# A change to a kernel

A Trainium2 kernel in raw Bass for eight cores. Each change is traced through the code before it is run; then its result is given, and at the end why.

## The inputs

From the reference program:

~~~python
kernel_name = 'mk_seq_postln_d1_jaxref_4096_8fc910'
def setup_inputs(seed: int = 0):
    np.random.seed(seed)
    _w = jnp.asarray
    def _L0_attn_setup():
        import jax, jax.numpy as jnp
        import numpy as np
        import math
        D_MODEL = 2048
        D_STATE = 16
        EXPAND = 2
        D_INNER = D_MODEL * EXPAND
        DT_RANK = math.ceil(D_MODEL / 16)
        BATCH, SEQ_LEN = (2, 512)
        key = jax.random.key(seed)
        ks = jax.random.split(key, 6)
        x = jax.random.normal(ks[0], (BATCH, SEQ_LEN, D_INNER), dtype=jnp.float32)
        A_log = jnp.log(jax.random.uniform(ks[1], (D_INNER, D_STATE), minval=0.5, maxval=16.0, dtype=jnp.float32))
        D = jnp.ones((D_INNER,), dtype=jnp.float32)
        x_proj_w = 0.02 * jax.random.normal(ks[2], (DT_RANK + 2 * D_STATE, D_INNER), dtype=jnp.float32)
        dt_init_std = DT_RANK ** (-0.5)
        dt_proj_w = jax.random.uniform(ks[3], (D_INNER, DT_RANK), minval=-dt_init_std, maxval=dt_init_std, dtype=jnp.float32)
        dt = jnp.exp(jax.random.uniform(ks[4], (D_INNER,), dtype=jnp.float32) * (math.log(0.1) - math.log(0.001)) + math.log(0.001))
        dt = jnp.clip(dt, 0.0001, None)
        dt_proj_b = dt + jnp.log(-jnp.expm1(-dt))
        return {'x': x, 'A_log': A_log, 'D': D, 'x_proj_w': x_proj_w, 'dt_proj_w': dt_proj_w, 'dt_proj_b': dt_proj_b}
    _L0_attn_in = _L0_attn_setup()
    def _L0_ffn_setup():
        import jax, jax.numpy as jnp
        import numpy as np
        QMAX = 127.0
        key = jax.random.key(seed)
        k1, k2 = jax.random.split(key)
        input_act = jax.random.normal(k1, (4, 2048, 4096), dtype=jnp.float32)
        weight = jax.random.normal(k2, (4096, 4096), dtype=jnp.float32) * 0.02
        return {'input_act': input_act, 'weight': weight}
    _L0_ffn_in = _L0_ffn_setup()
    _d = {
        "L0_attn_x": _L0_attn_in["x"],
        "L0_attn_A_log": _L0_attn_in["A_log"],
        "L0_attn_D": _L0_attn_in["D"],
        "L0_attn_x_proj_w": _L0_attn_in["x_proj_w"],
        "L0_attn_dt_proj_w": _L0_attn_in["dt_proj_w"],
        "L0_attn_dt_proj_b": _L0_attn_in["dt_proj_b"],
        "L0_ffn_weight": _L0_ffn_in["weight"],
    }
    _x0 = _d["L0_attn_x"]
    _d["L0_attn_x"] = jax.random.normal(jax.random.fold_in(jax.random.key(seed), 1), (4, 2048, 4096), dtype=_x0.dtype)
    del _x0
    return _d
~~~

## The kernel

This version passes the check below. Parts that the changes do not touch are left out, as marked.

~~~python
from contextlib import ExitStack
import numpy as np
import concourse.bass as bass
import concourse.mybir as mybir
from concourse.bass_utils import run_bass_kernel_spmd
F32 = mybir.dt.float32
BF16 = mybir.dt.bfloat16
F16 = mybir.dt.float16
AF = mybir.ActivationFunctionType
OP = mybir.AluOpType
AX = mybir.AxisListType
MAGIC = 1536.0
EPS = 1e-5
def _build(D, P, L, N, R):
    assert D == 4096 and P == 1024 and L == 1024 and N == 16 and R == 128
    T = P + L
    NT = D // 128
    G = NT * N
    NC8 = L // 128
    XP = R + 2 * N
    NB = D // 128
    NJ = D // 512
    nc = bass.Bass("TRN2", target_bir_lowering=False)
    def dram_in(name, shape, dt=F32):
        return nc.dram_tensor(name, shape, dt, kind="ExternalInput").ap()
    xT = dram_in("xT", [D, T])
    x_own = dram_in("x_own", [L, D])
    alog_in = dram_in("alog", [128, NT * N])
    dvec_in = dram_in("dvec", [128, NT])
    dtb_in = dram_in("dtb", [128, NT])
    xpw_in = dram_in("xpw", [128, NT * XP])
    dtw_in = dram_in("dtw", [R, D])
    W_in = dram_in("W", [D, D])
    identb_in = dram_in("identb", [128, 128], BF16)
    identh_in = dram_in("identh", [128, 128], F16)
    identf_in = dram_in("identf", [128, 128])
    out_hbm = nc.dram_tensor("out", [L, D], F32, kind="ExternalOutput").ap()
    c_hbm = nc.dram_tensor("c_st", [4, L], BF16).ap()
    yT_hbm = nc.dram_tensor("yT_st", [L, D], BF16).ap()
    r_hbm = nc.dram_tensor("r_st", [L, D], F32).ap()
    es = ExitStack()
    with es:
        def sem(name):
            return es.enter_context(nc.semaphore(name))
        l_small, l_xw, l_dw = sem("l_small"), sem("l_xw"), sem("l_dw")
        l_x = [sem(f"l_x{k}") for k in range(4)]
        l_w = [sem(f"l_w{k}") for k in range(5)]
        l_h = [sem(f"l_h{k}") for k in range(6)]
        l_u, l_up = sem("l_u"), sem("l_up")
        l_cst, l_C = sem("l_cst"), sem("l_C")
        l_xp, l_xo = sem("l_xp"), sem("l_xo")
        l_yst = [sem(f"l_yst{k}") for k in range(2)]
        l_xe = [sem(f"l_xe{k}") for k in range(2)]
        l_ye = sem("l_ye")
        l_W = [sem(f"l_W{k}") for k in range(2)]
        l_dch = [sem(f"l_dch{k}") for k in range(4)]
        l_rst = [sem(f"l_rst{k}") for k in range(4)]
        l_rl = [sem(f"l_rl{k}") for k in range(3)]
        l_out = [sem(f"l_out{k}") for k in range(3)]
        p_xproj, p_bt = sem("p_xproj"), sem("p_bt")
        p_dtp, p_c, p_P, p_O, p_y = sem("p_dtp"), sem("p_c"), sem("p_P"), sem("p_O"), sem("p_y")
        p_T, p_F, p_w = sem("p_T"), sem("p_F"), sem("p_w")
        v_xw, v_xc, v_A, v_bc, v_dtin = sem("v_xw"), sem("v_xc"), sem("v_A"), sem("v_bc"), sem("v_dtin")
        v_BT, v_dg, v_dD = sem("v_BT"), sem("v_dg"), sem("v_dD")
        v_R, v_c, v_P, v_O, v_w = sem("v_R"), sem("v_c"), sem("v_P"), sem("v_O"), sem("v_w")
        v_z, v_nm, v_am, v_qs = sem("v_z"), sem("v_nm"), sem("v_am"), sem("v_qs")
        v_wam, v_wqs, v_ev = sem("v_wam"), sem("v_wqs"), sem("v_ev")
        v_tiny = sem("v_tiny")
        v_asc, v_fo, v_r = sem("v_asc"), sem("v_fo"), sem("v_r")
        v_var, v_n = sem("v_var"), sem("v_n")
        a_A, a_xc, a_dtin = sem("a_A"), sem("a_xc"), sem("a_dtin")
        a_exp, a_ln = sem("a_exp"), sem("a_ln")
        a_E, a_dA, a_y = sem("a_E"), sem("a_dA"), sem("a_y")
        a_ssq, a_rs, a_q = sem("a_ssq"), sem("a_rs"), sem("a_q")
        a_wr = sem("a_wr")
        a_wq, a_ev, a_sq, a_fr = sem("a_wq"), sem("a_ev"), sem("a_sq"), sem("a_fr")
        g_dw, g_up, g_uo, g_x, g_w = sem("g_dw"), sem("g_up"), sem("g_uo"), sem("g_x"), sem("g_w")
        g_c = sem("g_c")
        g_d, g_eps, g_xm, g_dd = sem("g_d"), sem("g_eps"), sem("g_xm"), sem("g_dd")
        def sb(stack, name, cols, dt=F32, parts=128):
            return stack.enter_context(nc.sbuf_tensor(name, [parts, cols], dt))
        def pst(stack, name, cols, dt=F32):
            return stack.enter_context(nc.psum_tensor(name, [128, cols], dt))
        identb = sb(es, "identb_sb", 128, BF16)
        identh = sb(es, "identh_sb", 128, F16)
        identf = sb(es, "identf_sb", 128)
# ... lines 87 to 100 left out
        rssq = sb(es, "rssq", NC8 * NJ)
        fst = sb(es, "fst", NC8 * 8)
        esAD = ExitStack()
        dtin = sb(esAD, "dtin", T, BF16)
        dtw16 = sb(esAD, "dtw16", D, BF16)
        A_sb = sb(esAD, "A_sb", G)
        dtb = sb(esAD, "dtb_sb", NT)
        dvec = sb(esAD, "dvec_sb", NT)
        esX = ExitStack()
        alog = sb(esX, "alog_sb", G)
        xwf = sb(esX, "xwf", NT * XP)
        xw16 = sb(esX, "xw16", NT * XP, BF16)
        dwf = sb(esX, "dwf", D)
        xld = [sb(esX, f"xld{k}", T) for k in range(4)]
        xb = [sb(esX, f"xb{k}", T, BF16) for k in range(4)]
        ps_dtin = pst(esX, "ps_dtin", T)
        ps_bc = pst(esX, "ps_bc", T)
        esX.close()
        esD = ExitStack()
        BT = sb(esD, "BT", 2 * NC8 * 32, BF16)
        ones = sb(esD, "ones", 16, BF16)
        tot = [sb(esD, f"tot{k}", 1) for k in range(2)]
        carry = sb(esD, "carry", 2 * N)
        carryZ = sb(esD, "carryZ", 2 * 4)
        dD = [sb(esD, f"dD{k}", 128, BF16) for k in range(2)]
        xp = sb(esD, "xp", P)
        ebuf = sb(esD, "ebuf", 1024)
        dtp = [sb(esD, f"dtp{k}", P) for k in range(2)]
        up = [sb(esD, f"up{k}", P, BF16) for k in range(2)]
        upT = [sb(esD, f"upT{k}", P, BF16) for k in range(2)]
        Er = [sb(esD, f"Er{k}", P, BF16) for k in range(3)]
        Ez = [sb(esD, f"Ez{k}", P, BF16) for k in range(2)]
        wr = [sb(esD, f"wr{k}", P, BF16) for k in range(4)]
        wT = [sb(esD, f"wT{k}", P, BF16) for k in range(5)]
        diagB = sb(esD, "diagB", N * NC8 * 128, BF16)
        diagC = sb(esD, "diagC", N * NC8 * 128, BF16)
        xo = sb(esD, "xo", L)
        dto = [sb(esD, f"dto{k}", L) for k in range(3)]
        uo = sb(esD, "uo", L, BF16)
        Crep = sb(esD, "Crep", 4 * L, BF16)
        gz = [sb(esD, f"gz{k}", L, BF16) for k in range(2)]
        uT = [sb(esD, f"uT{k}", L, BF16) for k in range(2)]
        x16 = [sb(esD, f"x16{k}", L, BF16) for k in range(2)]
        dAr = [sb(esD, f"dAr{k}", L, BF16) for k in range(4)]
        hr = [sb(esD, f"hr{k}", L, BF16) for k in range(5)]
        hT = [sb(esD, f"hT{k}", L, BF16) for k in range(6)]
        yTs = sb(esD, "yTs", 2 * L, BF16)
        yT16 = [yTs[:, k * L : (k + 1) * L] for k in range(2)]
        bcS = yTs[0:32, :]
        ps_I = [pst(esD, f"ps_I{k}", L) for k in range(2)]
        ps_y = pst(esD, "ps_y", L)
        ps_dt = pst(esD, "ps_dt", 512)
        ps_c = pst(esD, "ps_c", 512)
        esD.close()
        esAD.close()
        esF = ExitStack()
        qb2 = sb(esF, "qb2", 2 * D, F16)
        qb = [qb2[:, k * D : (k + 1) * D] for k in range(2)]
# ... lines 159 to 175 left out
        LQ = len(units)
        units += [(NJ - 2, tt) for tt in range(4)] + [(NJ - 1, tt) for tt in range(4)]
        units += [(jg, tt) for tt in range(4, NC8) for jg in (NJ - 2, NJ - 1)]
        NQ = len(units)
        SQ = LQ + 4
        last_q = [units.index((NJ - 1, tt)) for tt in range(NC8)]
        stats_at = {last_q[tt] + 1: tt for tt in range(NC8)}
        norm_at = {last_q[tt] + 2: tt for tt in range(NC8)}
        PL = N + 7
        PZ = PL - 3
        ZN = (2, 6, 10, 14)
        def is_z(k):
            return k % N in ZN
        def nz(k):
            return 4 * (k // N) + sum(1 for z in ZN if z < k % N)
        def nx(k):
            return k - nz(k)
        turned, n_h = [0] * 6, []
        for k in range(G):
            turned[k % 6] += not is_z(k)
            n_h.append(turned[k % 6])
        items, slot_items = [("P", p) for p in range(PZ) if is_z(p)], {}
        for k in range(G):
            here = ([("P", k + PZ)] if k + PZ < G and is_z(k + PZ) else []) + [("O", k)]
            slot_items[k] = here
            items += here
        place = {it: k for k, it in enumerate(items)}
        mm_at, exp_at, ln_at = {}, {}, {}
        for i in range(2, NT):
            for c in range(4):
                mm_at[(i - 2) * N + 2 * c - 3] = (i, c)
                exp_at[(i - 2) * N + 2 * c - 2] = (i, c)
            for half in range(2):
                ln_at[(i - 2) * N + 4 * half + 1] = (i, half)
        diag_order = [("P", z) for z in ZN]
        for k in range(N):
            diag_order += [("B", k)] if k in ZN else [("B", k), ("C", k)]
        diag_at = {it: k for k, it in enumerate(diag_order)}
        y_at, c_at = {}, {}
        for p in range(PL - 4, G):
            if not is_z(p):
                c_at.setdefault(p - PL + 4 + (p % N == 0), []).append(p)
        for k in range(G):
            y_at.setdefault(k - k % N + max(k % N + 3, 5 + (k % N) // 2), []).append(k)
        def sE(tt):
            return (2, 4)[tt] if tt < 2 else tt + 4
        def sW(b):
            return (0, 1, 3, 5)[b] if b < 4 else b + 8
        def kE(tt, grp):
            return 4 * sE(tt) + grp
        def kW(b, grp):
            return 4 * sW(b) + grp
        blk = es.enter_context(nc.Block())
        @blk.sync
        def _(sp):
            sp.dma_start(out=xwf[:], in_=xpw_in[:]).then_inc(l_xw, 16)
            sp.dma_start(out=alog[:], in_=alog_in[:]).then_inc(l_small, 16)
            sp.dma_start(out=dtb[:], in_=dtb_in[:]).then_inc(l_small, 16)
            sp.dma_start(out=dvec[:], in_=dvec_in[:]).then_inc(l_small, 16)
            sp.dma_start(out=identb[:], in_=identb_in[:]).then_inc(l_small, 16)
            sp.dma_start(out=identh[:], in_=identh_in[:]).then_inc(l_small, 16)
            sp.dma_start(out=identf[:], in_=identf_in[:]).then_inc(l_small, 16)
            for i in range(NT):
                k = i % 4
                if i >= 4:
                    if i % 2 == 0:
                        sp.wait_ge(v_xc, (i - 4) // 2 + 1)
                    else:
                        sp.wait_ge(a_xc, (i - 4) // 2 + 1)
                sp.dma_start(out=xld[k][:], in_=xT[i * 128 : (i + 1) * 128, :]).then_inc(l_x[k], 16)
                if i == 3:
                    sp.dma_start(out=dwf[:], in_=dtw_in[:]).then_inc(l_dw, 16)
            sp.wait_ge(v_bc, 1)
            for k, z in enumerate(ZN):
                sp.dma_start(out=c_hbm[k : k + 1, :], in_=bcS[N + z : N + z + 1, P:T]).then_inc(l_cst, 16)
            sp.wait_ge(p_xproj, NT)
            sp.wait_ge(g_dw, 1)
            def load_xp(i):
                if i >= 1:
                    sp.wait_ge(g_up, i)
                sp.dma_start(out=xp[:], in_=xT[i * 128 : (i + 1) * 128, 0:P]).then_inc(l_xp, 16)
            def load_xo(i):
                if i >= 1:
                    sp.wait_ge(g_x, i)
                sp.dma_start(out=xo[:], in_=xT[i * 128 : (i + 1) * 128, P:T]).then_inc(l_xo, 16)
            load_xp(0)
            load_xo(0)
            sp.wait_ge(l_cst, 64)
            sp.dma_start(out=Crep[:], in_=bass.AP(c_hbm.tensor, 0, [[0, 128], [1, 4 * L]])).then_inc(l_C, 16)
            def by_piece(t):
                return t[:].rearrange("p (c d) -> p c d", d=128)
            def turn_u(i):
                sp.wait_ge(g_uo, i + 1)
                if i >= 2:
                    sp.wait_ge(p_O, N * (i - 1))
                sp.dma_start(out=by_piece(uT[i % 2]), in_=uo[:], transpose=True).then_inc(l_u, 16)
            def turn_up(i):
                sp.wait_ge(g_up, i + 1)
                if i >= 2:
                    sp.wait_ge(p_P, 4 * (i - 1))
                sp.dma_start(out=by_piece(upT[i % 2]), in_=up[i % 2][:], transpose=True).then_inc(l_up, 16)
            def turn_w(p):
                k = nx(p)
                if p < PL:
                    sp.wait_ge(v_w, k + 1)
                else:
                    sp.wait_ge(g_w, k + 1 - nx(PL))
                if k >= 5:
                    sp.wait_ge(p_c, k - 4)
                sp.dma_start(out=by_piece(wT[k % 5]), in_=wr[k % 4][:], transpose=True).then_inc(l_w[k % 5], 16)
            def turn_h(g):
                sp.wait_ge(v_O, g + 1)
                if g >= 6:
                    sp.wait_ge(p_y, g - 5)
                sp.dma_start(out=by_piece(hT[g % 6]), in_=hr[g % 5][:], transpose=True).then_inc(l_h[g % 6], 16)
            def store_y(i):
                sp.wait_ge(a_y, i + 1)
                sp.dma_start(
                    out=bass.AP(yT_hbm.tensor, i * 128, [[D, 128], [128 * D, NC8], [1, 128]]),
                    in_=yT16[i % 2],
                ).then_inc(l_yst[i % 2], 16)
            def load_early(k, c):
                cols = slice(c * D // 4, (c + 1) * D // 4)
                if k < 2:
                    sp.dma_start(out=Wn[k][:, cols], in_=W_in[k * 128 : (k + 1) * 128, cols]).then_inc(l_W[k], 16)
                else:
                    sp.dma_start(out=xe[0][:, cols], in_=x_own[0:128, cols]).then_inc(l_xe[0], 16)
            load_xp(1)
            turn_up(0)
            turn_u(0)
            for p in range(PL):
                if not is_z(p):
                    turn_w(p)
                if p == 8:
# ... lines 310 to 312 left out
            for g in range(G):
                i, n = divmod(g, N)
                if not is_z(g):
                    turn_h(g)
                if g + PL < G and not is_z(g + PL):
                    turn_w(g + PL)
                if n == 5 and i + 2 < NT:
                    turn_up(i + 2)
                if n == 5 and i >= 1:
                    store_y(i - 1)
                if n == 8 and i + 1 < NT:
                    turn_u(i + 1)
                if n == 4 and i + 3 < NT:
                    load_xp(i + 3)
                if n == 9 and i + 2 < NT:
                    load_xo(i + 2)
                if g == G - 18:
# ... lines 330 to 338 left out
            def load_x(tt):
                if tt >= 2:
                    sp.wait_ge(a_q, tt - 1)
                sp.dma_start(out=xe[tt % 2], in_=x_own[tt * 128 : (tt + 1) * 128, :]).then_inc(l_xe[tt % 2], 16)
            def load_y(tt):
                if tt >= 1:
                    sp.wait_ge(v_z, tt)
                sp.dma_start(out=ye[:], in_=yT_hbm[tt * 128 : (tt + 1) * 128, :]).then_inc(l_ye, 16)
            def load_r(tt):
                n = NJ - 1 if tt < 4 else NJ - 2
                q = units.index((n - 1, tt))
                sp.wait_ge(l_rst[q % 4], 16 * (q // 4 + 1))
                if tt < 2:
                    sp.wait_ge(a_wq, NB)
                elif tt == 2:
                    sp.wait_ge(p_T, 4 * (NC8 + NB))
                else:
                    sp.wait_ge(l_out[tt % 3], 16 * (tt // 3))
                sp.dma_start(out=rl[tt % 3][:, 0 : n * 512],
                             in_=r_hbm[tt * 128 : (tt + 1) * 128, 0 : n * 512]).then_inc(l_rl[tt % 3], 16)
# ... lines 359 to 371 left out
            def store_r(q):
                jg, tt = units[q]
                sp.wait_ge(v_r, q + 1)
                sp.dma_start(out=r_hbm[tt * 128 : (tt + 1) * 128, jg * 512 : (jg + 1) * 512],
                             in_=dch[q % 4][:]).then_inc(l_rst[q % 4], 16)
# ... lines 377 to 394 left out
            for q in range(1, NQ):
# ... lines 396 to 399 left out
                if q == SQ - 1:
                    for tt in range(3):
                        load_r(tt)
                if q - 2 in norm_at and norm_at[q - 2] + 3 < NC8:
                    load_r(norm_at[q - 2] + 3)
            for tt in range(5, NC8):
# ... lines 406 to 410 left out
        def _(pe):
            pe.wait_ge(v_xw, 1)
            for i in range(NT):
                if i % 2 == 0:
                    pe.wait_ge(v_xc, i // 2 + 1)
                else:
                    pe.wait_ge(a_xc, i // 2 + 1)
                for c in range(T // 512):
# ... lines 419 to 427 left out
            for c in range(2 * NC8):
                mm = pe.matmul(ps_bt[:, c * 32 : (c + 1) * 32], bcS[:, c * 128 : (c + 1) * 128],
                               identb[0:32, 0:32], is_transpose=True, start=True, stop=True)
            mm.then_inc(p_bt, 1)
            def dt_proj(i, c):
                if i == 0 and c == 0:
                    pe.wait_ge(v_dtin, 1)
                    pe.wait_ge(a_dtin, 1)
                    pe.wait_ge(g_dw, 1)
                if 4 * i + c > 0:
                    pe.wait_ge(a_exp, 4 * i + c)
                pe.matmul(ps_dt[:], dtw16[:, i * 128 : (i + 1) * 128], dtin[:, c * 512 : (c + 1) * 512],
                          start=True, stop=True).then_inc(p_dtp, 1)
            def last_state(p):
                i, n = divmod(p, N)
                if p == 0:
                    pe.wait_ge(v_BT, 1)
                if n == 0 and i >= 1:
                    pe.wait_ge(v_c, i)
                k = nx(p)
                pe.wait_ge(l_w[k % 5], 16 * (k // 5 + 1))
                o = (i % 2) * N + n
                for c in range(NC8):
                    mm = pe.matmul(ps_c[:, o : o + 1], wT[k % 5][:, c * 128 : (c + 1) * 128],
                                   BT[:, c * 32 + n : c * 32 + n + 1], start=(c == 0), stop=(c == NC8 - 1))
                mm.then_inc(p_c, 1)
            def free_I(it):
                k = place[it]
                if k >= 2:
                    kind, b = items[k - 2]
                    if kind == "P":
                        pe.wait_ge(v_P, nz(b) + 1)
                    else:
                        pe.wait_ge(v_O, b + 1)
                return ps_I[k % 2]
            def prefix_input(p):
                i, n = divmod(p, N)
                pe.wait_ge(l_up, 16 * (i + 1))
                if i == 0:
                    pe.wait_ge(v_dg, diag_at[("P", n)] + 1)
                ps = free_I(("P", p))
                for c in range(NC8):
                    o = (n * NC8 + c) * 128
                    mm = pe.matmul(ps[:, c * 128 : (c + 1) * 128], upT[i % 2][:, c * 128 : (c + 1) * 128],
                                   diagC[:, o : o + 128], start=True, stop=True)
                mm.then_inc(p_P, 1)
            def scan_input(g):
                i, n = divmod(g, N)
                if n == 0:
                    pe.wait_ge(l_u, 16 * (i + 1))
                if i == 0:
                    pe.wait_ge(v_dg, diag_at[("B", n)] + 1)
                ps = free_I(("O", g))
                for c in range(NC8):
                    o = (n * NC8 + c) * 128
                    mm = pe.matmul(ps[:, c * 128 : (c + 1) * 128], uT[i % 2][:, c * 128 : (c + 1) * 128],
                                   diagB[:, o : o + 128], start=True, stop=True)
                mm.then_inc(p_O, 1)
            def fill(it):
                kind, k = it
                if kind == "P":
                    prefix_input(k)
                else:
                    scan_input(k)
            def sum_states(g):
                i, n = divmod(g, N)
                if n == 0:
                    if i >= 1:
                        pe.wait_ge(a_y, i)
                    pe.wait_ge(g_x, i + 1)
                    pe.wait_ge(v_dD, i + 1)
                    for c in range(NC8):
                        pe.matmul(ps_y[:, c * 128 : (c + 1) * 128], x16[i % 2][:, c * 128 : (c + 1) * 128],
                                  dD[i % 2][:], start=(c % 4 == 0), stop=False)
                if is_z(g):
                    pe.wait_ge(g_c, nz(g) + 1)
                    for c in range(NC8):
                        mm = pe.matmul(ps_y[:, c * 128 : (c + 1) * 128], gz[nz(g) % 2][:, c * 128 : (c + 1) * 128],
                                       identb[:], start=False, stop=(n == N - 1 and c % 4 == 3))
                    mm.then_inc(p_y, 1)
                else:
                    if i == 0:
                        pe.wait_ge(v_dg, diag_at[("C", n)] + 1)
                    pe.wait_ge(l_h[g % 6], 16 * n_h[g])
                    for c in range(NC8):
                        o = (n * NC8 + c) * 128
                        mm = pe.matmul(ps_y[:, c * 128 : (c + 1) * 128], diagC[:, o : o + 128],
                                       hT[g % 6][:, c * 128 : (c + 1) * 128], start=False,
                                       stop=(n == N - 1 and c % 4 == 3))
                    mm.then_inc(p_y, 1)
            for c in range(4):
                dt_proj(0, c)
            for c in range(4):
                dt_proj(1, c)
            ahead = items[: place[("O", 0)] + 1]
            fill(ahead[0])
            fill(ahead[1])
            ahead = ahead[2:]
            for p in range(PL - 4):
                if not is_z(p):
                    last_state(p)
                elif ahead:
                    fill(ahead.pop(0))
            for it in ahead:
                fill(it)
# ... lines 533 to 544 left out
            def free_T(k):
                if k >= 2:
                    if k % 2 == 0:
                        pe.wait_ge(v_ev, k // 2)
                    else:
                        pe.wait_ge(a_ev, k // 2)
            def transpose_q(tt, grp):
                k = kE(tt, grp)
                if grp == 0:
                    pe.wait_ge(a_q, tt + 1)
                free_T(k)
                for c in range(8):
                    o = (grp * 8 + c) * 128
                    mm = pe.matmul(ps_T[k % 2][:, c * 128 : (c + 1) * 128], qb[sE(tt) % 2][:, o : o + 128], identh[:],
                                   is_transpose=True, start=True, stop=True)
                mm.then_inc(p_T, 1)
            def transpose_W(b, grp):
                k = kW(b, grp)
                if grp == 0:
                    pe.wait_ge(a_wq, b + 1)
                free_T(k)
                for c in range(8):
                    o = (grp * 8 + c) * 128
                    mm = pe.matmul(ps_T[k % 2][:, c * 128 : (c + 1) * 128], qb[sW(b) % 2][:, o : o + 128], identh[:],
                                   is_transpose=True, start=True, stop=True)
                mm.then_inc(p_T, 1)
            def ffn(jg, tt, half=None):
                q = units.index((jg, tt))
                if jg == 0:
                    n = 2 * (max(sW(3), sE(tt)) + 1)
                    pe.wait_ge(v_ev, n)
                    pe.wait_ge(a_ev, n)
                elif tt == 0:
                    pe.wait_ge(v_ev, 24 + 8 * jg)
                    pe.wait_ge(a_ev, 24 + 8 * jg)
                if q >= 5:
                    pe.wait_ge(v_fo, q - 4)
                kts = range(NT) if half is None else range(half * NT // 2, (half + 1) * NT // 2)
                for kt in kts:
                    mm = pe.matmul(ps_F[q % 5][:], xqT[:, kt * L + tt * 128 : kt * L + (tt + 1) * 128],
# ... lines 585 to 587 left out
            def spread_scale(jg):
                pe.wait_ge(v_wqs, 4 * jg + 4)
                if jg >= 1:
                    pe.wait_ge(a_wr, jg)
                for c in range(4):
                    b = 4 * jg + c
                    mm = pe.matmul(ps_W[:, c * 128 : (c + 1) * 128], wsc[:, b : b + 1].to_broadcast([128, 128]),
                                   identf[:], is_transpose=True, start=True, stop=True)
                mm.then_inc(p_w, 1)
            def turn_x(tt):
                for grp in range(4):
                    transpose_q(tt, grp)
            def turn_W(b):
                for grp in range(4):
                    transpose_W(b, grp)
# ... lines 603 to 646 left out
        def _(act):
# ... lines 648 to 651 left out
            for i in range(1, NT, 2):
                act.wait_ge(l_x[i % 4], 16 * (i // 4 + 1))
                if i >= 4:
                    act.wait_ge(p_xproj, i - 3)
                act.activation(xb[i % 4][:], xld[i % 4][:], AF.Copy).then_inc(a_xc, 1)
            act.wait_ge(p_xproj, NT)
            act.activation(dtin[:, 0:1024], ps_dtin[:, 0:1024], AF.Copy).then_inc(a_dtin, 1)
            def exp_dt(i, c):
                act.wait_ge(p_dtp, 4 * i + c + 1)
                if c % 2 == 0 and 2 * i + c // 2 > 0:
                    act.wait_ge(a_ln, 2 * i + c // 2)
                act.activation(ebuf[:, (c % 2) * 512 : (c % 2 + 1) * 512], ps_dt[:], AF.Exp,
                               bias=dtb[:, i : i + 1]).then_inc(a_exp, 1)
            def ln_dt(i, half):
                act.wait_ge(a_exp, 4 * i + 2 * half + 2)
                if half == 0:
# ... lines 668 to 671 left out
                    act.activation(dtp[i % 2][:], ebuf[:], AF.Ln, bias=1.0,
                                   accum_out=tot[i % 2][:]).then_inc(a_ln, 1)
                else:
                    if i >= 3:
                        act.wait_ge(a_dA, N * (i - 2))
                        act.wait_ge(g_uo, i - 2)
                    act.activation(dto[i % 3][:], ebuf[:], AF.Ln, bias=1.0).then_inc(a_ln, 1)
            def prepare(i):
                exp_dt(i, 0)
                exp_dt(i, 1)
                ln_dt(i, 0)
                exp_dt(i, 2)
                exp_dt(i, 3)
                ln_dt(i, 1)
            def decay_prefix(p):
                i, n = divmod(p, N)
                if n == 0:
                    act.wait_ge(v_R, i + 1)
                if is_z(p):
                    dst = Ez[nz(p) % 2]
                    if nz(p) >= 2:
                        act.wait_ge(v_P, nz(p) - 1)
                else:
                    k = nx(p)
                    dst = Er[k % 3]
                    if k >= 3:
                        if k - 3 < nx(PL):
                            act.wait_ge(v_w, k - 2)
                        else:
                            act.wait_ge(g_w, k - 2 - nx(PL))
                act.activation(dst[:], dtp[i % 2][:], AF.Exp,
                               scale=A_sb[:, p : p + 1]).then_inc(a_E, 1)
            def decay_own(g):
                i, n = divmod(g, N)
                if n == 0:
                    act.wait_ge(a_ln, 2 * i + 2)
                if g >= 4:
                    act.wait_ge(v_O, g - 3)
                act.activation(dAr[g % 4][:], dto[i % 3][:], AF.Exp,
                               scale=A_sb[:, g : g + 1]).then_inc(a_dA, 1)
            def evac_y(i):
                act.wait_ge(p_y, N * (i + 1))
                if i >= 2:
                    act.wait_ge(l_yst[i % 2], 16 * (i // 2))
                act.activation(yT16[i % 2], ps_y[:], AF.Copy).then_inc(a_y, 1)
            act.wait_ge(v_dtin, 1)
            act.wait_ge(g_dw, 1)
            act.wait_ge(v_A, 1)
            prepare(0)
            for p in range(5):
                decay_prefix(p)
            prepare(1)
            for p in range(5, PL):
                decay_prefix(p)
            decay_own(0)
            decay_own(1)
            decay_own(2)
            exp_dt(*exp_at[-2])
            for g in range(G):
                i, n = divmod(g, N)
                if g + PL < G:
                    decay_prefix(g + PL)
                if g + 3 < G:
                    decay_own(g + 3)
                if i >= 1 and n == 3:
                    evac_y(i - 1)
                if g in exp_at:
                    exp_dt(*exp_at[g])
                if g in ln_at:
                    ln_dt(*ln_at[g])
            evac_y(NT - 1)
            def row_scale(tt):
                act.wait_ge(g_d, tt + 1)
                if sE(tt) >= 2:
                    act.wait_ge(p_T, 4 * (sE(tt) - 1))
                act.activation(qb[sE(tt) % 2][:].bitcast(BF16), xe[tt % 2], AF.Square,
                               accum_out=dssq[:, tt : tt + 1]).then_inc(a_ssq, 1)
                act.wait_ge(a_ssq, tt + 1)
                act.activation(dlnv[:, tt : tt + 1], dssq[:, tt : tt + 1], AF.Ln, scale=1.0 / D,
                               bias=eps_sb[:]).then_inc(a_rs, 1)
                act.wait_ge(a_rs, 2 * tt + 1)
                act.activation(drstd[:, tt : tt + 1], dlnv[:, tt : tt + 1], AF.Exp, scale=-0.5).then_inc(a_rs, 1)
            def quant_x(tt):
                act.wait_ge(v_qs, tt + 1)
                act.activation(qb[sE(tt) % 2][:], xe[tt % 2], AF.Copy, scale=dqs[:, tt : tt + 1],
                               bias=MAGIC).then_inc(a_q, 1)
            def load_W(b):
                act.wait_ge(a_wq, b - 1)
                act.dma_start(out=Wn[b % 2][:], in_=W_in[b * 128 : (b + 1) * 128, :]).then_inc(l_W[b % 2], 16)
            def quant_W(b):
                act.wait_ge(v_wqs, b + 1)
                if sW(b) >= 2:
                    act.wait_ge(p_T, 4 * (sW(b) - 1))
                act.activation(qb[sW(b) % 2][:], Wn[b % 2][:], AF.Copy, scale=wqs[:, b : b + 1],
                               bias=MAGIC).then_inc(a_wq, 1)
                if b + 2 < NB and b not in (1, 2, 3):
                    load_W(b + 2)
            def evac_q(tt, grp):
                k = kE(tt, grp)
                act.wait_ge(p_T, k + 1)
                dst = bass.AP(xqT, grp * 8 * L + tt * 128, [[NT * L, 128], [L, 8], [1, 128]])
                act.activation(dst, ps_T[k % 2][:].rearrange("p (a b) -> p a b", b=128), AF.Copy,
                               bias=-MAGIC).then_inc(a_ev, 1)
            def evac_W(b, grp):
                k = kW(b, grp)
                act.wait_ge(p_T, k + 1)
                if b >= 4 and b < 8:
                    act.wait_ge(a_q, NC8)
                dst = bass.AP(slab[(b // 4) % 2], grp * 8 * 512 + (b % 4) * 128, [[NT * 512, 128], [512, 8], [1, 128]])
                act.activation(dst, ps_T[k % 2][:].rearrange("p (a b) -> p a b", b=128), AF.Copy,
                               bias=-MAGIC).then_inc(a_ev, 1)
            def scale_rows(jg):
                act.wait_ge(p_w, jg + 1)
                if jg >= 2:
                    act.wait_ge(v_fo, NC8 * (jg - 1))
                act.activation(wscR[jg % 2][:], ps_W[:], AF.Copy).then_inc(a_wr, 1)
            def square_r(q):
                jg, tt = units[q]
                act.wait_ge(v_r, q + 1)
                if q >= 2:
                    act.wait_ge(a_sq, q - 1)
                src = dch[q % 4][:] if q < SQ else rl[tt % 3][:, jg * 512 : (jg + 1) * 512]
                o = jg * NC8 + tt
                act.activation(sqj[q % 2][:], src, AF.Square, accum_out=rssq[:, o : o + 1]).then_inc(a_sq, 1)
            def final_scale(tt):
                f = tt * 8
                act.wait_ge(v_var, tt + 1)
                act.activation(fst[:, f + 4 : f + 5], fst[:, f + 3 : f + 4], AF.Ln, bias=eps_sb[:]).then_inc(a_fr, 1)
                act.wait_ge(a_fr, 2 * tt + 1)
                act.activation(fst[:, f + 5 : f + 6], fst[:, f + 4 : f + 5], AF.Exp, scale=-0.5).then_inc(a_fr, 1)
            def store_out(tt):
                act.wait_ge(v_n, tt + 1)
                act.dma_start(out=out_hbm[tt * 128 : (tt + 1) * 128, :], in_=rl[tt % 3]).then_inc(l_out[tt % 3], 16)
# ... lines 805 to 879 left out
        def _(v):
            tiny = [0]
            def step(ins):
                ins.then_inc(v_tiny, 1)
                tiny[0] += 1
                v.wait_ge(v_tiny, tiny[0])
# ... lines 886 to 900 left out
            v.memset(ones[:], 1.0)
            v.tensor_copy(BT[:], ps_c[:].bitcast(BF16)[:, 0:512]).then_inc(v_BT, 1)
            def reverse_sum(i):
                v.wait_ge(a_ln, 2 * i + 1)
                v.wait_ge(g_up, i + 1)
                nc.vector.tensor_tensor_scan(dtp[i % 2][:], bass.AP(ones, 0, [[16, 128], [0, P]]), dtp[i % 2][:], tot[i % 2][:],
                                             OP.mult, OP.subtract).then_inc(v_R, 1)
            def diagonals(it):
                kind, n = it
                k = n if kind == "P" else NC8 * 32 + n if kind == "B" else NC8 * 32 + N + n
                dst = diagB if kind == "B" else diagC
                eye = bass.AP(identb, 0, [[128, 128], [0, NC8], [1, 128]])
                col = bass.AP(BT, k, [[2 * NC8 * 32, 128], [32, NC8], [0, 128]])
                v.tensor_tensor(dst[:, n * L : (n + 1) * L].rearrange("p (c t) -> p c t", t=128), eye, col,
                                OP.mult).then_inc(v_dg, 1)
            def weigh_first(p):
                i, n = divmod(p, N)
                k = nx(p)
                v.wait_ge(a_E, p + 1)
                if n == 0:
                    v.wait_ge(g_up, i + 1)
                if k >= 4:
                    v.wait_ge(l_w[(k - 4) % 5], 16 * ((k - 4) // 5 + 1))
                v.tensor_tensor(wr[k % 4][:], Er[k % 3][:], up[i % 2][:], OP.mult).then_inc(v_w, 1)
            def last_state_z(p):
                i, n = divmod(p, N)
                o = (i % 2) * 4 + ZN.index(n)
                v.wait_ge(a_E, p + 1)
                v.wait_ge(p_P, nz(p) + 1)
                if i >= 2:
                    v.wait_ge(v_O, N * (i - 2) + n + 1)
                E = Ez[nz(p) % 2]
                nc.vector.scalar_tensor_tensor(E[:], E[:], 1.0, ps_I[place[("P", p)] % 2][:],
                                               OP.mult, OP.mult, accum_out=carryZ[:, o : o + 1]).then_inc(v_P, 1)
            def diag_D(i):
                if i >= 2:
                    v.wait_ge(p_y, N * (i - 2) + 1)
                v.tensor_scalar_mul(dD[i % 2][:], identb[:], dvec[:, i : i + 1]).then_inc(v_dD, 1)
            def take_carry(i):
                v.wait_ge(p_c, nx(N * (i + 1)))
                if i >= 2:
                    v.wait_ge(v_O, N * (i - 1))
                o = (i % 2) * N
                v.tensor_copy(carry[:, o : o + N], ps_c[:, o : o + N]).then_inc(v_c, 1)
            def scan(g):
                i, n = divmod(g, N)
                v.wait_ge(a_dA, g + 1)
                v.wait_ge(p_O, g + 1)
                if g >= 5:
                    b = g - 5
                    if is_z(b):
                        v.wait_ge(g_c, nz(b) + 1)
                    else:
                        v.wait_ge(l_h[b % 6], 16 * n_h[b])
                if is_z(g):
                    v.wait_ge(v_P, nz(g) + 1)
                    o = (i % 2) * 4 + ZN.index(n)
                    first = carryZ[:, o : o + 1]
                else:
                    if n == 0:
                        v.wait_ge(v_c, i + 1)
                    o = g % (2 * N)
                    first = carry[:, o : o + 1]
                nc.vector.tensor_tensor_scan(hr[g % 5][:], dAr[g % 4][:], ps_I[place[("O", g)] % 2][:], first,
                                             OP.mult, OP.add).then_inc(v_O, 1)
            v.wait_ge(v_BT, 1)
            for it in diag_order[:4]:
                diagonals(it)
            reverse_sum(0)
            left = diag_order[4:]
            for p in range(PL):
                if not is_z(p):
                    weigh_first(p)
                if p >= 3 and is_z(p - 3):
                    last_state_z(p - 3)
                if p == 11:
                    reverse_sum(1)
                diagonals(left.pop(0))
            for it in left:
                diagonals(it)
            diag_D(0)
            take_carry(0)
            for g in range(G):
                i, n = divmod(g, N)
                if g + PZ < G and is_z(g + PZ):
                    last_state_z(g + PZ)
                scan(g)
                if n == 6 and i + 2 < NT:
                    reverse_sum(i + 2)
                if n == 10 and i + 1 < NT:
                    diag_D(i + 1)
                if n == 13 and i + 1 < NT:
                    take_carry(i + 1)
            def add_y(tt):
                v.wait_ge(l_xe[tt % 2], 16 * (tt // 2 + (1 if tt % 2 else 4)))
                v.wait_ge(l_ye, 16 * (tt + 1))
                nc.vector.scalar_tensor_tensor(xe[tt % 2], xe[tt % 2], 1.0, ye[:], OP.mult, OP.add,
                                               accum_out=zsum[:, tt : tt + 1]).then_inc(v_z, 1)
                v.wait_ge(v_z, tt + 1)
                v.tensor_scalar_mul(nmean[:, tt : tt + 1], zsum[:, tt : tt + 1], -1.0 / D).then_inc(v_nm, 1)
            def absmax_d(tt):
                v.wait_ge(g_d, tt + 1)
                v.reduce_max(damax[:, tt : tt + 1], xe[tt % 2], axis=AX.X,
                             apply_absolute_value=True).then_inc(v_am, 1)
                v.wait_ge(v_am, tt + 1)
                step(v.reciprocal(dqs[:, tt : tt + 1], damax[:, tt : tt + 1]))
                v.tensor_scalar_mul(dqs[:, tt : tt + 1], dqs[:, tt : tt + 1], 127.0).then_inc(v_qs, 1)
            def act_scale(tt):
                v.wait_ge(a_rs, 2 * tt + 2)
                v.tensor_scalar(asc[:, tt : tt + 1], damax[:, tt : tt + 1], drstd[:, tt : tt + 1], 1.0 / 127.0,
                                OP.mult, OP.mult).then_inc(v_asc, 1)
            def absmax_W(b):
                v.wait_ge(l_W[b % 2], 16 * (b // 2 + 4))
                v.reduce_max(wamax[:, b : b + 1], Wn[b % 2][:], axis=AX.X,
                             apply_absolute_value=True).then_inc(v_wam, 1)
                v.wait_ge(v_wam, b + 1)
                step(v.reciprocal(wrec[:, b : b + 1], wamax[:, b : b + 1]))
                v.tensor_scalar_mul(wsc[:, b : b + 1], wamax[:, b : b + 1], 1.0 / 127.0)
                v.tensor_scalar_mul(wqs[:, b : b + 1], wrec[:, b : b + 1], 127.0).then_inc(v_wqs, 1)
            def evac_q(tt, grp):
                k = kE(tt, grp)
                v.wait_ge(p_T, k + 1)
                dst = bass.AP(xqT, grp * 8 * L + tt * 128, [[NT * L, 128], [L, 8], [1, 128]])
                v.tensor_scalar_add(dst, ps_T[k % 2][:].rearrange("p (a b) -> p a b", b=128),
                                    -MAGIC).then_inc(v_ev, 1)
            def evac_W(b, grp):
                k = kW(b, grp)
                v.wait_ge(p_T, k + 1)
                if b >= 4 and b < 8:
                    v.wait_ge(a_q, NC8)
                dst = bass.AP(slab[(b // 4) % 2], grp * 8 * 512 + (b % 4) * 128, [[NT * 512, 128], [512, 8], [1, 128]])
                v.tensor_scalar_add(dst, ps_T[k % 2][:].rearrange("p (a b) -> p a b", b=128),
                                    -MAGIC).then_inc(v_ev, 1)
            def ffn_out(q):
# ... lines 1035 to 1044 left out
                if q < SQ:
                    dst = dch[q % 4][:]
                else:
                    dst = rl[tt % 3][:, jg * 512 : (jg + 1) * 512]
                    if tt < 2:
                        v.wait_ge(a_wq, NB)
                    elif tt == 2:
                        v.wait_ge(p_T, 4 * (NC8 + NB))
                    else:
                        v.wait_ge(l_out[tt % 3], 16 * (tt // 3))
                o = jg * NC8 + tt
                nc.vector.scalar_tensor_tensor(dst, dch[q % 4][:], drstd[:, tt : tt + 1], o16[q % 2][:],
                                               OP.mult, OP.add, accum_out=rsum[:, o : o + 1]).then_inc(v_r, 1)
            def final_stats(tt):
                f = tt * 8
                v.wait_ge(v_r, last_q[tt] + 1)
                v.wait_ge(a_sq, last_q[tt] + 1)
                step(v.reduce_sum(fst[:, f : f + 1], bass.AP(rsum, tt, [[NC8 * NJ, 128], [NC8, NJ]]), axis=AX.X))
                step(v.tensor_scalar_mul(fst[:, f : f + 1], fst[:, f : f + 1], 1.0 / D))
                step(v.reduce_sum(fst[:, f + 1 : f + 2], bass.AP(rssq, tt, [[NC8 * NJ, 128], [NC8, NJ]]), axis=AX.X))
                step(v.tensor_tensor(fst[:, f + 2 : f + 3], fst[:, f : f + 1], fst[:, f : f + 1], OP.mult))
                nc.vector.scalar_tensor_tensor(fst[:, f + 3 : f + 4], fst[:, f + 1 : f + 2], 1.0 / D,
                                               fst[:, f + 2 : f + 3], OP.mult, OP.subtract).then_inc(v_var, 1)
            def final_norm(tt):
                f = tt * 8
                v.wait_ge(a_fr, 2 * tt + 2)
                v.wait_ge(l_rl[tt % 3], 16 * (tt // 3 + 1))
                v.tensor_scalar(rl[tt % 3], rl[tt % 3], fst[:, f : f + 1], fst[:, f + 5 : f + 6],
                                OP.subtract, OP.mult).then_inc(v_n, 1)
# ... lines 1074 to 1146 left out
        def _(g_):
# ... lines 1148 to 1150 left out
            def prefix_u(i):
                g_.wait_ge(a_ln, 2 * i + 1)
                g_.wait_ge(l_xp, 16 * (i + 1))
                if i >= 2:
                    g_.wait_ge(l_up, 16 * (i - 1))
                    g_.wait_ge(v_w, min(nx(N * (i - 1)), nx(PL)))
                    if i >= 3:
                        g_.wait_ge(g_w, nx(N * (i - 1)) - nx(PL))
                g_.tensor_tensor(up[i % 2][:], dtp[i % 2][:], xp[:], OP.mult).then_inc(g_up, 1)
            def own_u(i):
                g_.wait_ge(a_ln, 2 * i + 2)
                g_.wait_ge(l_xo, 16 * (i + 1))
                if i >= 1:
                    g_.wait_ge(l_u, 16 * i)
                g_.tensor_tensor(uo[:], dto[i % 3][:], xo[:], OP.mult).then_inc(g_uo, 1)
            def cast_x(i):
                if i >= 2:
                    g_.wait_ge(p_y, N * (i - 2) + 1)
                g_.tensor_copy(x16[i % 2][:], xo[:]).then_inc(g_x, 1)
            def weigh(p):
                i, n = divmod(p, N)
                k = nx(p)
                g_.wait_ge(a_E, p + 1)
                if n == 0:
                    g_.wait_ge(g_up, i + 1)
                g_.wait_ge(l_w[(k - 4) % 5], 16 * ((k - 4) // 5 + 1))
                g_.tensor_tensor(wr[k % 4][:], Er[k % 3][:], up[i % 2][:], OP.mult).then_inc(g_w, 1)
            def times_C(g):
                z = nz(g)
                if z == 0:
                    g_.wait_ge(l_C, 16)
                if z >= 2:
                    g_.wait_ge(p_y, (z - 2) // 4 * N + ZN[(z - 2) % 4] + 1)
                g_.wait_ge(v_O, g + 1)
                o = (z % 4) * L
                g_.tensor_tensor(gz[z % 2][:], hr[g % 5][:], Crep[:, o : o + L], OP.mult).then_inc(g_c, 1)
# ... lines 1187 to 1202 left out
            def centre(tt):
                g_.wait_ge(v_nm, tt + 1)
                g_.tensor_scalar(xe[tt % 2], xe[tt % 2], 1.0, nmean[:, tt : tt + 1], OP.mult, OP.add).then_inc(g_d, 1)
            def residual(q):
                jg, tt = units[q]
                g_.wait_ge(l_dch[q % 4], 32 * (q // 4 + 1))
                if q < NC8:
                    g_.wait_ge(v_nm, tt + 1)
                g_.tensor_scalar(dch[q % 4][:], dch[q % 4][:], 1.0, nmean[:, tt : tt + 1],
                                 OP.mult, OP.add).then_inc(g_xm, 1)
                g_.wait_ge(g_xm, q + 1)
                g_.tensor_tensor(dch[q % 4][:], dch[q % 4][:], ych[q % 4][:], OP.add).then_inc(g_dd, 1)
# ... lines 1215 to 1222 left out
_NC_CACHE = {}
def kernel(L0_attn_x, L0_attn_A_log, L0_attn_D, L0_attn_x_proj_w,
# ... lines 1225 to 1227 left out
    B, Tfull, Dm = x.shape
    A_log = np.asarray(L0_attn_A_log, np.float32)
    N = A_log.shape[1]
    R = np.asarray(L0_attn_dt_proj_w).shape[1]
    P = Tfull // 2
    L = Tfull // 2
    NT = Dm // 128
# ... lines 1235 to 1238 left out
    def by_tile(a):
        a = np.asarray(a, np.float32).reshape(NT, 128, -1)
        return np.ascontiguousarray(a.transpose(1, 0, 2).reshape(128, -1))
    alog = by_tile(A_log)
    dvec = by_tile(L0_attn_D)
# ... lines 1244 to 1247 left out
    identb = np.eye(128, dtype=np.float32).astype(ml_dtypes.bfloat16)
# ... lines 1249 to 1269 left out
~~~

## The check

Each version is built for the chip and then run in the instruction-level simulator with its race detector on. The run must end, and the outputs must be finite and agree with the reference within bounds. A version can fail by a data race, a semaphore race, a deadlock, NaN or inf, wrong values, a read of memory that it has not written, or a refusal by the build. The simulator fills memory that was never written with NaN and refuses most reads of bytes that still belong to an earlier tile.

## Change 1, to the kernel above

~~~diff
--- before.py
+++ after.py
@@ -61,7 +61,8 @@
         p_dtp, p_c, p_P, p_O, p_y = sem("p_dtp"), sem("p_c"), sem("p_P"), sem("p_O"), sem("p_y")
         p_T, p_F, p_w = sem("p_T"), sem("p_F"), sem("p_w")
         v_xw, v_xc, v_A, v_bc, v_dtin = sem("v_xw"), sem("v_xc"), sem("v_A"), sem("v_bc"), sem("v_dtin")
-        v_BT, v_dg, v_dD = sem("v_BT"), sem("v_dg"), sem("v_dD")
+        v_BT, v_dg = sem("v_BT"), sem("v_dg")
+        a_dg, a_dD = sem("a_dg"), sem("a_dD")
         v_R, v_c, v_P, v_O, v_w = sem("v_R"), sem("v_c"), sem("v_P"), sem("v_O"), sem("v_w")
         v_z, v_nm, v_am, v_qs = sem("v_z"), sem("v_nm"), sem("v_am"), sem("v_qs")
         v_wam, v_wqs, v_ev = sem("v_wam"), sem("v_wqs"), sem("v_ev")
@@ -119,6 +120,7 @@
         esD = ExitStack()
         BT = sb(esD, "BT", 2 * NC8 * 32, BF16)
         ones = sb(esD, "ones", 16, BF16)
+        CTf = sb(esD, "CTf", NC8 * N)
         tot = [sb(esD, f"tot{k}", 1) for k in range(2)]
         carry = sb(esD, "carry", 2 * N)
         carryZ = sb(esD, "carryZ", 2 * 4)
@@ -208,8 +210,9 @@
             for half in range(2):
                 ln_at[(i - 2) * N + 4 * half + 1] = (i, half)
         diag_order = [("P", z) for z in ZN]
+        act_diags = [k for k in range(N) if k not in ZN][-6:]
         for k in range(N):
-            diag_order += [("B", k)] if k in ZN else [("B", k), ("C", k)]
+            diag_order += [("B", k)] if k in ZN or k in act_diags else [("B", k), ("C", k)]
         diag_at = {it: k for k, it in enumerate(diag_order)}
         y_at, c_at = {}, {}
         for p in range(PL - 4, G):
@@ -495,7 +498,7 @@
                     if i >= 1:
                         pe.wait_ge(a_y, i)
                     pe.wait_ge(g_x, i + 1)
-                    pe.wait_ge(v_dD, i + 1)
+                    pe.wait_ge(a_dD, i + 1)
                     for c in range(NC8):
                         pe.matmul(ps_y[:, c * 128 : (c + 1) * 128], x16[i % 2][:, c * 128 : (c + 1) * 128],
                                   dD[i % 2][:], start=(c % 4 == 0), stop=False)
@@ -506,7 +509,9 @@
                                        identb[:], start=False, stop=(n == N - 1 and c % 4 == 3))
                     mm.then_inc(p_y, 1)
                 else:
-                    if i == 0:
+                    if i == 0 and n in act_diags:
+                        pe.wait_ge(a_dg, act_diags.index(n) + 1)
+                    elif i == 0:
                         pe.wait_ge(v_dg, diag_at[("C", n)] + 1)
                     pe.wait_ge(l_h[g % 6], 16 * n_h[g])
                     for c in range(NC8):
@@ -717,12 +722,26 @@
             act.wait_ge(v_dtin, 1)
             act.wait_ge(g_dw, 1)
             act.wait_ge(v_A, 1)
+            def diag_D(i):
+                if i >= 2:
+                    act.wait_ge(p_y, N * (i - 2) + 1)
+                act.activation(dD[i % 2][:], identb[:], AF.Copy, scale=dvec[:, i : i + 1]).then_inc(a_dD, 1)
+            def diag_C(n):
+                act.wait_ge(v_BT, 2)
+                for c in range(NC8):
+                    o = (n * NC8 + c) * 128
+                    ins = act.activation(diagC[:, o : o + 128], identb[:], AF.Copy, scale=CTf[:, c * N + n : c * N + n + 1])
+                ins.then_inc(a_dg, 1)
             prepare(0)
             for p in range(5):
                 decay_prefix(p)
             prepare(1)
             for p in range(5, PL):
                 decay_prefix(p)
+                if p % 3 == 2 and p // 3 - 2 in range(len(act_diags)):
+                    diag_C(act_diags[p // 3 - 2])
+            diag_C(act_diags[5])
+            diag_D(0)
             decay_own(0)
             decay_own(1)
             decay_own(2)
@@ -735,6 +754,8 @@
                     decay_own(g + 3)
                 if i >= 1 and n == 3:
                     evac_y(i - 1)
+                if n == 10 and i + 1 < NT:
+                    diag_D(i + 1)
                 if g in exp_at:
                     exp_dt(*exp_at[g])
                 if g in ln_at:
@@ -932,10 +953,6 @@
                 E = Ez[nz(p) % 2]
                 nc.vector.scalar_tensor_tensor(E[:], E[:], 1.0, ps_I[place[("P", p)] % 2][:],
                                                OP.mult, OP.mult, accum_out=carryZ[:, o : o + 1]).then_inc(v_P, 1)
-            def diag_D(i):
-                if i >= 2:
-                    v.wait_ge(p_y, N * (i - 2) + 1)
-                v.tensor_scalar_mul(dD[i % 2][:], identb[:], dvec[:, i : i + 1]).then_inc(v_dD, 1)
             def take_carry(i):
                 v.wait_ge(p_c, nx(N * (i + 1)))
                 if i >= 2:
@@ -964,6 +981,8 @@
                 nc.vector.tensor_tensor_scan(hr[g % 5][:], dAr[g % 4][:], ps_I[place[("O", g)] % 2][:], first,
                                              OP.mult, OP.add).then_inc(v_O, 1)
             v.wait_ge(v_BT, 1)
+            v.tensor_copy(CTf[:].rearrange("p (c n) -> p c n", n=N),
+                          bass.AP(BT, NC8 * 32 + N, [[2 * NC8 * 32, 128], [32, NC8], [1, N]])).then_inc(v_BT, 1)
             for it in diag_order[:4]:
                 diagonals(it)
             reverse_sum(0)
@@ -975,10 +994,10 @@
                     last_state_z(p - 3)
                 if p == 11:
                     reverse_sum(1)
-                diagonals(left.pop(0))
+                if left:
+                    diagonals(left.pop(0))
             for it in left:
                 diagonals(it)
-            diag_D(0)
             take_carry(0)
             for g in range(G):
                 i, n = divmod(g, N)
@@ -987,8 +1006,6 @@
                 scan(g)
                 if n == 6 and i + 2 < NT:
                     reverse_sum(i + 2)
-                if n == 10 and i + 1 < NT:
-                    diag_D(i + 1)
                 if n == 13 and i + 1 < NT:
                     take_carry(i + 1)
             def add_y(tt):
~~~

### Trace

1. The hunks, in order.
 - Semaphores: `v_dD` goes, `a_dg` and `a_dD` arrive.
 - `CTf` (`NC8 * N` = 128 fp32, 512 bytes per partition) enters the `esD` stack after `ones` and before `tot`.
 - `act_diags` is added; its ("C", k) entries leave `diag_order`.
 - `sum_states` waits on `a_dD`, and for six n on `a_dg`.
 - ACT gains `diag_D`, `diag_C` and their calls.
 - VectorE loses `diag_D`, writes `CTf` with a second `v_BT` increment, and guards `left.pop(0)`.

2. Counts. The states outside `ZN` are 0, 1, 3, 4, 5, 7, 8, 9, 11, 12, 13, 15, so `act_diags` = 8, 9, 11, 12, 13, 15. `diag_order` holds 4 + 16 + 6 = 26 entries, and 22 remain in `left` for the 23 trips of `range(PL)`. The last trip finds it empty, which `if left:` covers. On ACT, `p % 3 == 2` with `p // 3 - 2` in 0..5 gives p = 8, 11, 14, 17, 20, for indices 0 to 4; p = 5 gives -1. `diag_C(act_diags[5])` then makes the sixth. PE waits for `act_diags.index(n) + 1`, at most 6, and the increments come in that order.

3. Can a `v_BT` waiter be fooled by the second increment? PE and VectorE wait for 1, which only the BT copy can bring; ACT waits for 2, which needs both. Both come from VectorE, with `v.wait_ge(v_BT, 1)` between them. The reader of `CTf` on ACT thus follows its writer. The AP starts at 272 and steps 32 per chunk over 16 columns: element c*32 + 272 + n, the same as column C in `diagonals`, whose k is `NC8 * 32 + N + n`.

4. Does ACT hang at p = 8 on `v_BT` 2? The VectorE copy precedes every `a_E` wait in that program and needs only PE's transposes. No cycle forms. `diag_D(i + 1)` at slot 16i + 10 waits for `p_y` 16(i-1)+1; `y_at` puts `sum_states(16(i-1))` in slot 16(i-1)+5, well before. `sum_states(16(i+1))` needs `a_dD` i+2, issued at slot 16i+10.

5. Operand legality: an ACTIVATE takes `[128,1]` pointer scales, per the Trainium skill's ScalarE page; `CTf` and `dvec` are fp32 and the outputs are bf16 in SBUF. For `identb` and `dvec`, six DMAs share `l_small`, so only 96 identifies any of them. `dtb`, which ACT already reads, is among them; the ACT wait itself lies in left-out lines 648 to 651. By `v_BT` 2, PE has also used `identb`.

6. Space. `esD` was, raw: 1736 bytes up to the end of `dD`, then 192512 from `xp` to `yTs`: 194248. `esAD` is 4096 + 8192 + 2048 + 128 + 128 = 14592. The printed members of `es` are 1024 + 256 + 256. That totals 210376, with lines 87 to 100 unseen (small statistics by their use, around 1 KiB). The usable limit is about 208 KiB. Another 512 bytes appears to fit, though the exact total cannot be formed.

7. The insertion also moves addresses. `esAD` and `esD` close before `esF` opens, so `esF` lies on the same bytes, starting where `dtin` starts. `qb2` is first: 2 * 4096 * 2 = 16384 bytes. It therefore ends at byte 16384 - 14592 = 1792 of `esD`. Before the change `dD` ended at 1736 raw; if each small tensor takes a multiple of 32 bytes (1024 + 32 + 64 + 128 + 32 + 512), `dD` ended at exactly 1792 and `xp` began there. After the change `dD` ends at 2248 or 2304, so `dD` lies across byte 1792.

8. Does anything write `esF` while `dD` is live? `load_early` does: it fills quarters of `Wn[0]`, `Wn[1]` and `xe[0]`, 3 * 16384 = 49152 bytes, and the SP loop has a branch at `g == G - 18` = 494, with its body left out. Other buffers must already be dead beneath them. With PL = 23, the prefix work ends at slot 488, so `xp`, `ebuf`, `dtp`, `up`, `upT`, `Er`, `Ez`, `wr` and `wT` are dying by then. They run from 1792 to 55040, 53248 bytes. Right after come `diagB` and `diagC`, live until the end. Thus the three early destinations fit only in that stretch, with 4096 bytes of slack.

9. Their exact start is in left-out lines 159 to 175. Directly behind `qb2`, `Wn[0]` starts at 1792 and its 4096-byte quarters coincided with `xp`, `ebuf`, `dtp0` and `dtp1`. That fit, down to quarter size, is strong evidence of the layout. Unless at least 512 bytes of another tensor intervene, the first quarter now covers bytes 1792 to 5888, meaning all or nearly all of both `dD` tiles, and the first part of `xp`.

10. Liveness of `dD` at the end: ACT writes `dD[1]` by `diag_D(31)` at slot 490; PE reads it in `sum_states(496)`, which `y_at` places at 496 - 0 + max(3, 5) = slot 501. SP at slot 494 has waited only for `v_O` of the scans through `turn_h`, plus waits that freed the prefix buffers. A printed wait that puts the load behind `p_y` 497 is absent: `turn_h(494)` is skipped because 494 % 16 = 14 is in `ZN`, and `turn_h(493)` asks for `p_y` 488. Step 9's overlap then leaves DMA writes into `dD[1]` unordered with PE's read of it. Whether the unseen wait reaches that far is not printed, but `xp`, the old tenant, needed only `g_up`.

11. Do other shifted quarters matter? Each now covers the final 512 bytes of the buffer ahead of it, all prefix-side buffers that the same slots leave dead. `CTf` itself falls under `qb2`, written only in the later stage.

12. Weighing: counts, semaphores, operands and ACT ordering hold. The one fault traced is the 512-byte displacement of `dD` under the early weight load, likely rather than certain because the `esF` order and SP's waits are left out. A race of the `Wn[0]` load with PE's read of `dD` would be met first, before any wrong sum is compared. The forecast is a data race.

Verdict before the run: it fails with a data race (chance of passing: 27 in 100).

### Result

The version failed with a data race.

~~~text
RaceCondition: Single-core race (core 0)
WRITE(Wn0) without proper synchronization with prior op WRITE(dD1) which is Activation instruction #1326, but this WRITE is only synchronized with Activation instructions through #1325. The current op is SDMA packets on HWDGE queue of SP (qSPDynamicHW) engines 0,1,2,3,4,5,6,7,8,9,10,11,12,13,14,15 (#958 on engine 0).
Prior Instruction I-24755 : ACT Activation out=[dt.bfloat16@dD1_set:[[128, 128], [1, 128]]] in=[dt.bfloat16@identb_sb_set:[[128, 128], [1, 128]], 0, dt.float32@dvec_sb_set+31:[[32, 128], [1, 1]], 0] func=ActivationFunctionType.Copy  update:S[a_dD]++1
Current Instruction I-2757 :  SP DMACopy out=[dt.float32@Wn0_set:[[4096, 128], [1, 1024]]] in=[dt.float32@W_set:[[4096, 128], [1, 1024]]] queue=qSPDynamicHW mode=Copy oob_is_err=True cce_op=AluOpType.bypass single_packet=False ant_dge_precooked=True  update:S[l_W0]+=16
~~~

## Trying a fix

Steps 7, 9 and 10 found this. `WRITE(Wn0)`, the first quarter, meets ACT #1326, the `dD1` write with `dvec_sb_set+31`; the load is ordered only through #1325. `CTf` must stop displacing `dD`; placed after `yTs`, it displaces no other buffer either.

~~~diff
--- before.py
+++ after.py
@@ -121,5 +121,4 @@
         BT = sb(esD, "BT", 2 * NC8 * 32, BF16)
         ones = sb(esD, "ones", 16, BF16)
-        CTf = sb(esD, "CTf", NC8 * N)
         tot = [sb(esD, f"tot{k}", 1) for k in range(2)]
         carry = sb(esD, "carry", 2 * N)
@@ -148,4 +147,5 @@
         hT = [sb(esD, f"hT{k}", L, BF16) for k in range(6)]
         yTs = sb(esD, "yTs", 2 * L, BF16)
+        CTf = sb(esD, "CTf", NC8 * N)
         yT16 = [yTs[:, k * L : (k + 1) * L] for k in range(2)]
         bcS = yTs[0:32, :]
~~~

Every other `esD` tensor returns to its address in the passing kernel, so the early quarters again start behind `dD`. The space total stays that of the version that reached the simulator. `CTf` may now lie under a late `esF` buffer, but its last reads on ACT precede `decay_own(0)`, far before that stage. What remains is a fault in the moved ACT work that the race hid; that seems unlikely, since the run had got to the last channel tile. Chance of passing: 88 in 100.

The patched version passed the check.

The run confirms that moving `CTf` behind `yTs` removes the race and that the ACT work for `dD` and `diagC` passes; the patched version was not run on a chip. It cures the fault without an added wait and keeps all of the change, with no overlap given up. That the early quarters "again start behind `dD`" rests on left-out lines.

## Why change 1 failed

Tensors of a closed stack share bytes with the next one, and a wait or a disjoint address keeps their uses apart; the code's stack reuse shows it. Before the change, address alone kept `dD` safe: the load likely fell on `xp`, whose last use `g_up` reports. A chip could be harmed: the Trainium skill's page on the architecture calls unsynchronised access to the same memory a real hazard. Which access lands first was not run.

The trace in hindsight. Steps 7, 9 and 10 decided it. Three statements are false. Step 8: "the prefix work ends at slot 488" holds for `turn_w` and `decay_prefix`; `last_state_z(510)` comes at slot 490 (510 - 20), and `c_at` puts state 511 at 492. Step 10: SP "has waited only for `v_O`" plus freeing waits; it also took `a_y` in `store_y(29)` and `g_uo` in `turn_u(31)`. Step 12: "PE's read of `dD`" is not the reported pair; it is ACT's write of `dD1`. Steps 8 to 10 rested on left-out lines, the `esF` order and the waits before `load_early`. The failing run settles that the overlap exists and that no wait covers `diag_D(31)`; the patched version shows that placing `CTf` last is enough.

To carry over. When a small tensor is inserted into a stack whose bytes a later stage reuses while the earlier stage still runs, add up the addresses of every tensor behind it and check that each one still live either stays clear of the later stage's early writes or is ordered with them by a wait.
